# Normalised cross-attention with residual, then a gated feed-forward with scaled weights

A Trainium2 kernel in raw Bass, and a series of changes to it. Each change is traced through the code, then its result is given.

The kernel handles the batches one by one in a software-pipelined attention phase, then runs a tiled feed-forward over all tokens. The sync queue loads most inputs and stores results, the tensor engine multiplies into eight PSUM banks, the vector and scalar engines evacuate and normalise, and gpsimd computes reciprocal roots, scales probabilities and forms most of the low fp16 halves. Normalised activations are split into fp16 high and low parts, transposed by DMA, all but the last batch into `turned`, and placed in `xT` for the feed-forward. Each engine has its own instruction block, and counting semaphores order every hand-over between engines. PSUM banks and several SBUF regions serve different phases in turn.

## The inputs

The reference program's inputs, by name, type and shape:

~~~text
x: float32 [16, 128, 1024]
ctx_4096: float32 [16, 128, 1024]
L0_xattn_Wq: float32 [128, 128]
L0_xattn_bq: float32 [128]
L0_xattn_Wk: float32 [128, 128]
L0_xattn_bk: float32 [128]
L0_xattn_Wv: float32 [128, 128]
L0_xattn_bv: float32 [128]
L0_xattn_Wo: float32 [128, 128]
L0_xattn_bo: float32 [128]
L0_ffn_w1: int32 [22016, 64]
L0_ffn_s1: float32 [44032]
L0_ffn_w2: int32 [22016, 64]
L0_ffn_s2: float32 [44032]
L0_ffn_w3: int32 [22016, 64]
L0_ffn_s3: float32 [44032]
~~~

## The kernel

This version passes the check below. Parts that the changes do not touch are left out, as marked.

~~~python
import concourse.bass as bass
from concourse import mybir
from contextlib import ExitStack
def kernel_body(nc, x, ctx_in, wq, bq, wk, bk, wv, bv, wo, bo, w1, s1, w2, s2, w3, s3, out):
    fp32, fp16, i32 = mybir.dt.float32, mybir.dt.float16, mybir.dt.int32
    ALU, ACT, AX = mybir.AluOpType, mybir.ActivationFunctionType, mybir.AxisListType
    B, D, L = x.shape
    P = 128
    H = 8
    LH = L // H
    HH = H // 2
    HL = HH * LH
    G = 64
    F = w1.shape[0] * 2 * G // L
    NT = -(-F // P)
    LAST = F - (NT - 1) * P
    K = L // P
    T = B * D
    TW = 512
    TS = T // TW
    TOK = TW // P
    YG = TOK * L // 512
    GT = TS * YG
    ROWG = F // G
    MB = L // (2 * P)
    EPS = 1e-5
    SCALE = float(LH) ** -0.5
    XS = 10
    WS = 11
    HSH = 13
    TINY = 2.0 ** -40
    LAG = YG + 1
    WARM = 48
    with ExitStack() as stack:
        def sb(name, shape, dt):
            return stack.enter_context(nc.sbuf_tensor(name, shape, dt))
        def sem(name):
            return stack.enter_context(nc.semaphore(name))
# ... lines 39 to 81 left out
        def part(n, count, dt=fp32):
            view = shared[:, n * L:(n + count) * L]
            return view if dt is fp32 else view.bitcast(dt)
        ctx = [part(0, 1), part(1, 1)]
        vbuf = [part(2, 1), part(3, 1)]
        xn, qT, kT, prob, wop, x2 = (part(n, 1) for n in range(4, 10))
        x2_16 = xT[:, B - 1].rearrange("p h k s -> p (h k s)")
        turned = xT[:, B - 2].rearrange("p h k s -> p (h k s)")
        x2_16_last = part(1, 1, fp16)
        w_nat = part(9, 1)
# ... lines 92 to 95 left out
        w13 = [w13_even[:, :], part(6, 2, fp16)]
        w2T = [part(8, 1, fp16), part(9, 1, fp16)]
        def w13_at(slot, which, half):
            o = (2 * which + half) * L
            return w13[slot][:, o:o + L]
        def w2_at(slot, half, odd):
            return w2T[slot][:, half * L:(half + 1) * L].rearrange("p (m r c) -> p r m c", m=MB, r=2)[:, odd]
        bank = [stack.enter_context(nc.psum_tensor(f"bank{n}", [P, 512], fp32)) for n in range(8)]
        q_ps, k_ps, v_ps, s_ps = bank[0:2], bank[2:4], bank[4:6], bank[6:8]
        wop_ps, y_ps = bank[4:6], bank[2:4]
        a_ps, b_ps, o_ps, end_ps = [bank[0], bank[2]], [bank[1], bank[3]], bank[4:6], bank[6:8]
        s_scales = sem("s_scales")
        s_proj_in = sem("s_proj_in")
        s_bias_in = sem("s_bias_in")
        s_ident = sem("s_ident")
        s_projT = sem("s_projT")
        s_proj = sem("s_proj")
        s_bias = sem("s_bias")
        s_smax = sem("s_smax")
# ... lines 115 to 123 left out
        s_q, s_k, s_v = sem("s_q"), sem("s_k"), sem("s_v")
        s_qe, s_ke, s_ve = sem("s_qe"), sem("s_ke"), sem("s_ve")
        s_score = sem("s_score")
        s_nmax = sem("s_nmax")
# ... lines 128 to 149 left out
        def after(eng, s, count):
            if not (type(count) is int and count <= 0):
                eng.wait_ge(s, count)
        def num(at):
            return 2 * at[0] + at[1]
        def nxt(at):
            return (at[0], 1) if at[1] == 0 else (at[0] + 1, 0)
        def prv(at):
            return (at[0], 0) if at[1] == 1 else (at[0] - 1, 1)
        END = ((NT - 1) // 2, 1)
        def ups(n):
            return min(GT, n * 4 // 3)
        def ends(n):
            return max(0, (n - LAG) * 4 // 3)
        def is_end(at):
            return type(at[0]) is int and at == END
        def mat(at, m):
            if is_end(at) and m == 2:
                return 3 * NT - 2, 0, (3 * NT - 2) // 2
            return 3 * num(at) + m, (3 * at[1] + m) % 2, 3 * at[0] + (3 * at[1] + m) // 2
# ... lines 170 to 172 left out
        block = stack.enter_context(nc.Block())
        @block.sync
        def _(sp):
            def load_batch(at):
                b = num(at)
                after(sp, s_mv1, b - 1)
                sp.dma_start(acc[:, bass.ds(b, 1), :], x[bass.ds(b, 1)].rearrange("b s l -> s b l")).then_inc(x_in[at[1]], 16)
                after(sp, s_v, 2 * (b - 1))
                sp.dma_start(ctx[at[1]], ctx_in[bass.ds(b, 1)].rearrange("b s l -> s (b l)")).then_inc(c_in[at[1]], 16)
            def load_weights(at, m):
                n, slot, _ = mat(at, m)
                i = num(at)
                dst = raw[:, slot, :]
                after(sp, s_unp, n - 1)
                if m < 2:
                    src = w1_rows if m == 0 else w3_rows
                    d = dst[:, 0:K * G].rearrange("p (c j) -> p c j", c=K)
                    half = K // 2
                    if is_end(at):
                        for rows, w in ((d[0:LAST], w3_rows), (d[LAST:P], w1_rows)):
                            sp.dma_start(rows, w[i * P:F]).then_inc(raw_in[slot], 16)
                    else:
                        for c in (0, half):
                            sp.dma_start(d[:, c:c + half, :], src[bass.ds(i * P, P), c:c + half, :]).then_inc(raw_in[slot], 16)
                else:
                    d = dst.rearrange("p (m r j) -> p m r j", m=MB, r=3)
                    first = ROWG // 2 + i
                    sp.dma_start(d[:, :, 0:1, :], w2_rows[:, :, bass.ds(i, 1), :]).then_inc(raw_in[slot], 16)
                    if is_end(at):
                        sp.dma_start(d[:, :, 1:2, :], w2_rows[:, :, first:first + 1, :]).then_inc(raw_in[slot], 16)
                    else:
                        sp.dma_start(d[:, :, 1:3, :], w2_rows[:, :, bass.ds(first, 2), :]).then_inc(raw_in[slot], 16)
            load_batch((0, 0))
            with nc.allow_non_contiguous_dma(reason="biases and scales, once"):
                for row, b in ((bk_row, bk), (bq_row, bq)):
                    sp.dma_start(row[:, :], b.rearrange("(a o) -> a o", a=1).to_broadcast([P, P])).then_inc(s_bias_in, 16)
                for col, b in ((bv_col, bv), (bo_col, bo)):
                    sp.dma_start(col[:, :], b.rearrange("(o a) -> o a", a=1)).then_inc(s_bias_in, 16)
                load_batch((0, 1))
                full = (NT - 1) * P
                for s, s_sb, half in ((s1, s1_sb, slice(LAST, P)), (s3, s3_sb, slice(0, LAST))):
                    rows = s.rearrange("(h g) -> h g", g=2 * K)
                    sp.dma_start(s_sb[:, :, :], rows[0:full].rearrange("(i p) g -> p i g", p=P)).then_inc(s_scales, 16)
                    sp.dma_start(s31_sb[half, :], rows[full:F]).then_inc(s_scales, 16)
                pairs = s2.rearrange("(m p r k) -> m p r k", p=P, r=2, k=ROWG)
                for m in range(MB):
                    sp.dma_start(s2_sb[:, 2 * m:2 * m + 2, 0:ROWG], pairs[m]).then_inc(s_scales, 16)
            load_weights((0, 0), 0)
            load_weights((0, 0), 1)
            with sp.Fori(1, B // 2) as u:
                load_batch((u, 0))
                load_batch((u, 1))
            load_weights((0, 0), 2)
            with sp.Fori(0, (NT - 2) // 2) as u:
                for at in ((u, 1), (u + 1, 0)):
                    for m in range(3):
                        load_weights(at, m)
            load_weights(END, 0)
            load_weights(END, 2)
            with sp.Fori(0, B) as b:
                sp.wait_ge(s_acc_end, 2 * (b + 1))
                sp.dma_start(out[bass.ds(b, 1)].rearrange("b s l -> s b l"), acc[:, bass.ds(b, 1), :]).then_inc(s_out, 16)
            sp.wait_ge(s_out, 16 * B)
        @block.gpsimd
        def _(pool):
# ... lines 238 to 244 left out
            def gate():
                nc.gpsimd.tensor_tensor(gate_pool[:, :], neg_half[:, :], neg_half[:, :], ALU.add)
            def rstd(b, s_ln, ln, s_rstd, r, s_nb, nb, s_used):
                pool.wait_ge(s_ln, 2 * (b + 1))
                after(pool, s_used, b)
                nc.gpsimd.tensor_tensor(r[:, :], ln[:, 1:2], neg_half[:, :], ALU.pow).then_inc(s_rstd, 1)
                pool.wait_ge(s_rstd, b + 1)
                nc.gpsimd.tensor_tensor(nb[:, :], ln[:, 0:1], r[:, :], ALU.mult).then_inc(s_nb, 1)
            def rstd_1(at):
                rstd(num(at), s_ln1, ln1, s_rstd1, rstd1, s_nb1, nb1, s_xn)
            def rstd_2(at):
                rstd(num(at), s_ln2, ln2, s_rstd2, rstd2, s_nb2, nb2, s_x2)
            def scale_prob(at):
                b = num(at)
                for hf in range(2):
                    pool.wait_ge(s_rinv, 2 * b + hf + 1)
                    p = prob[:, hf * HL:(hf + 1) * HL].rearrange("p (h e) -> p h e", h=HH)
                    r = rinv[:, hf * HH:(hf + 1) * HH].unsqueeze(2).to_broadcast([P, HH, LH])
                    nc.gpsimd.tensor_tensor(p, p, r, ALU.mult).then_inc(s_prob, 1)
            def x_low(at, last=False):
                b = num(at)
                pool.wait_ge(s_xhi, b + 1)
                dst = (x2_16_last if last else x2_16)[:, L:2 * L]
                hi = (x2_16_last if last else x2_16)[:, 0:L]
                nc.gpsimd.tensor_tensor(dst, x2, hi, ALU.subtract).then_inc(s_xlo, 1)
            def att_step(at, first=False, ahead=True, first_weights=False):
                if not first:
                    rstd_2(prv(at))
                scale_prob(at)
                if first_weights:
                    split((0, 0), 2)
                if ahead:
                    rstd_1(nxt(nxt(at)))
                if not first:
                    x_low(prv(at))
            def normalise_scales():
                pool.wait_ge(s_pow, 8)
                every = slice(0, P)
                for done, (s_sb, rows, n) in enumerate((
                        (s1_sb[:, :, :], every, 0), (s3_sb[:, :, :], every, 1), (s2_sb[:, :, 0:ROWG], every, 2),
                        (s31_sb[0:LAST, :], slice(0, LAST), 1), (s31_sb[LAST:P, :], slice(LAST, P), 0))):
                    if rows != every:
                        pool.wait_ge(s_sc, done)
                    nc.gpsimd.tensor_scalar(s_sb, s_sb, winv[rows, n:n + 1], 1.0, ALU.mult, ALU.mult).then_inc(s_sc, 1)
                pool.wait_ge(s_sc, 5)
                nc.gpsimd.tensor_scalar(s2_sb[:, :, ROWG:ROWG + 1], s2_sb[:, :, ROWG - 1:ROWG], 1.0, 1.0, ALU.mult, ALU.mult).then_inc(s_sc, 1)
            def split(at, m):
                n, slot, _ = mat(at, m)
                f = q_int[:, slot, :].bitcast(fp32)
                pool.wait_ge(s_wf, n + 1)
                before, tile = ((m + 1) % 3, num(at) + m // 2) if not is_end(at) or m < 2 else (2, num(at))
                after(pool, w_in[before], 16 * tile)
                gate()
                nc.gpsimd.tensor_scalar(w_nat16[:, slot, 0, :], f, 1.0, 1.0, ALU.mult, ALU.mult).then_inc(s_whi, 1)
                pool.wait_ge(s_whi, n + 1)
                nc.gpsimd.tensor_tensor(w_nat16[:, slot, 1, :], f, w_nat16[:, slot, 0, :], ALU.subtract).then_inc(s_wlo, 1)
            def h_low(at, t):
                n = TS * num(at) + t
                o = t * TW
                pool.wait_ge(s_hhi, n + 1)
                nc.gpsimd.tensor_tensor(h_lo[at[1]][:, o:o + TW], h32[t % 2], h_hi[at[1]][:, o:o + TW],
                                        ALU.subtract).then_inc(s_hlo, 1)
            def ffn_step(at):
                for t in range(TS):
                    if t < 3 and not (t == 1 and is_end(nxt(at))):
                        split(nxt(at), t)
                    h_low(at, t)
            rstd_1((0, 0))
            rstd_1((0, 1))
            att_step((0, 0), first=True)
            att_step((0, 1))
            pool.wait_ge(s_smax, 5)
            nc.gpsimd.partition_all_reduce(smax_all[:, :], smax[:, :], P, bass.bass_isa.ReduceOp.max).then_inc(s_smax_all, 1)
            att_step((1, 0))
            normalise_scales()
            att_step((1, 1))
            att_step((2, 0))
            split((0, 0), 0)
            att_step((2, 1))
            split((0, 0), 1)
            with pool.Fori(3, B // 2 - 1) as u:
                att_step((u, 0))
                att_step((u, 1))
            last = B // 2 - 1
            att_step((last, 0), ahead=False)
            att_step((last, 1), ahead=False, first_weights=True)
            rstd_2((last, 1))
            h_low((0, 0), 0)
            x_low((last, 1), last=True)
            h_low((0, 0), 1)
            split((0, 1), 0)
            h_low((0, 0), 2)
            split((0, 1), 1)
            h_low((0, 0), 3)
            split((0, 1), 2)
            ffn_step((0, 1))
            with pool.Fori(1, NT // 2 - 1) as u:
                ffn_step((u, 0))
                ffn_step((u, 1))
            ffn_step((NT // 2 - 1, 0))
        @block.scalar
        def _(act):
            def copy_v(at):
                b = num(at)
                for hf in range(2):
                    act.wait_ge(s_v, 2 * b + hf + 1)
                    after(act, s_att, 2 * (b - 1))
                    nc.scalar.activation(vbuf[at[1]][:, hf * HL:(hf + 1) * HL], v_ps[hf][:, :], ACT.Identity,
                                         bias=bv_col[:, 0:1]).then_inc(s_ve, 1)
            def exps(at):
                b = num(at)
                for h in range(H):
                    hf, o = h // HH, (h % HH) * LH
                    if h % HH == 0:
                        act.wait_ge(s_nmax, 2 * b + hf + 1)
                        after(act, s_wop, 2 * b)
                        after(act, s_rinv, 2 * b)
                    nc.scalar.activation(prob[:, h * LH:(h + 1) * LH], s_ps[hf][:, o:o + LH], ACT.Exp,
                                         bias=nmax[:, h:h + 1], accum_out=rsum[:, h:h + 1]).then_inc(s_exp, 1)
            def copy_wop(at):
                b = num(at)
                for hf in range(2):
                    act.wait_ge(s_wop, 2 * b + hf + 1)
                    after(act, s_att, 2 * b)
                    nc.scalar.activation(wop[:, hf * HL:(hf + 1) * HL], wop_ps[hf][:, :], ACT.Copy).then_inc(s_wope, 1)
            def x_high(at, last=False):
                b = num(at)
                act.wait_ge(s_x2, b + 1)
                after(act, s_turned, 16 * b)
                dst = (x2_16_last if last else x2_16)[:, 0:L]
                nc.scalar.activation(dst, x2, ACT.Copy).then_inc(s_xhi, 1)
            def turn_x(at, dst=turned, src=x2_16):
                b = num(at)
                act.wait_ge(s_xlo, b + 1)
                after(act, s_xT, 16 * min(b, B - 2) if type(b) is int else 16 * b)
                nc.scalar.sem_inc(s_turn, 1)
                act.dma_start(dst.rearrange("p (c s) -> p c s", s=D), src, transpose=True).then_inc(s_turned, 16)
            def place_xT(at):
                b = num(at)
                act.wait_ge(s_turned, 16 * (b + 1))
                act.dma_start(xT[:, bass.ds(b, 1)].rearrange("p b h k s -> p (b h k s)"), turned).then_inc(s_xT, 16)
            def norm(b, s_nb, nb, r, dst, s_free, used, s_done):
                after(act, s_free, used)
                act.wait_ge(s_nb, b + 1)
                nc.scalar.activation(dst, acc[:, bass.ds(b, 1), :].rearrange("p a l -> p (a l)"), ACT.Identity,
                                     bias=nb[:, 0:1], scale=r[:, 0:1]).then_inc(s_done, 1)
            def norm_1(at):
                norm(num(at), s_nb1, nb1, rstd1, xn, s_q, 2 * num(at), s_xn)
            def norm_2(at):
                norm(num(at), s_nb2, nb2, rstd2, x2, s_xlo, num(at), s_x2)
            def att_step(at, first=False, second=True, ahead=True, first_weights=False):
                exps(at)
                if second:
                    turn_x(prv(prv(at)))
                copy_v(nxt(at))
                if not first:
                    norm_2(prv(at))
                copy_wop(at)
                if first_weights:
                    weight_slot((0, 0), 0)
                    weight_slot((0, 0), 1)
                if second:
                    place_xT(prv(prv(at)))
                if not first:
                    x_high(prv(at))
                if ahead:
                    norm_1(nxt(nxt(at)))
            def weight_slot(at, m):
                n, slot, _ = mat(at, m)
                i = num(at)
                if m < 2:
                    after(act, s_ab, TS * (i - 1))
                    dst = w13[at[1]][:, 2 * m * L:2 * (m + 1) * L]
                else:
                    after(act, s_y, GT * (i - 1))
                    dst = w2T[at[1]]
                act.wait_ge(s_wlo, n + 1)
                nc.scalar.sem_inc(s_turn, 1)
                act.dma_start(dst.rearrange("p (c r) -> p c r", r=P), w_nat16[:, slot, :, :].rearrange("p h l -> p (h l)"),
                              transpose=True).then_inc(w_in[m], 16)
            def silu(at, t):
                n = TS * num(at) + t
                act.wait_ge(s_ab, n + 1)
                after(act, s_h, n - 1)
                if is_end(at):
                    nc.scalar.activation(silu_sb[t % 2][0:LAST], a_ps[t % 2][LAST:P, :], ACT.Silu,
                                         scale=a_scale[LAST:P, 0:1]).then_inc(s_silu, 1)
                else:
                    nc.scalar.activation(silu_sb[t % 2], a_ps[t % 2][:, :], ACT.Silu, scale=a_scale[:, 0:1]).then_inc(s_silu, 1)
            def h_high(at, t):
                rows = slice(0, LAST if is_end(at) else P)
                act.wait_ge(s_h, TS * num(at) + t + 1)
                after(act, s_y, GT * (num(at) - 1))
                nc.scalar.activation(h_hi[at[1]][rows, t * TW:(t + 1) * TW], h32[t % 2][rows], ACT.Copy).then_inc(s_hhi, 1)
            def ffn_step(at):
                for t in range(TS):
                    silu(at, t)
                    if t == 0:
                        weight_slot(at, 2)
                    elif t < 3 and not is_end(at) and not (t == 2 and is_end(nxt(at))):
                        weight_slot(nxt(at), t - 1)
                    h_high(at, t)
            for n, w in enumerate((wk, wv, wq, wo)):
                act.dma_start(w_nat[:, n * P:(n + 1) * P], w).then_inc(s_proj_in, 16)
            act.wait_ge(s_projT, 4)
            for n in range(4):
                nc.scalar.activation(wT[:, n, :], bank[6][:, n * P:(n + 1) * P], ACT.Copy).then_inc(s_proj, 1)
            act.wait_ge(s_bias_in, 16 * 4)
            norm_1((0, 0))
            copy_v((0, 0))
            norm_1((0, 1))
            att_step((0, 0), first=True, second=False)
            att_step((0, 1), second=False)
            att_step((1, 0))
            att_step((1, 1))
            with act.Fori(2, B // 2 - 1) as u:
                att_step((u, 0))
                att_step((u, 1))
            last = B // 2 - 1
            att_step((last, 0), ahead=False, first_weights=True)
            exps((last, 1))
            turn_x((last - 1, 1))
            norm_2((last, 0))
            place_xT((last - 1, 1))
            x_high((last, 0))
            copy_wop((last, 1))
            act.wait_ge(s_pow, 8)
            silu((0, 0), 0)
            h_high((0, 0), 0)
            turn_x((last, 0))
            norm_2((last, 1))
            silu((0, 0), 1)
            x_high((last, 1), last=True)
            h_high((0, 0), 1)
            turn_x((last, 1), dst=x2_16, src=x2_16_last)
            act.wait_ge(s_att, 2 * B)
            weight_slot((0, 0), 2)
            silu((0, 0), 2)
            weight_slot((0, 1), 0)
            h_high((0, 0), 2)
            weight_slot((0, 1), 1)
            silu((0, 0), 3)
            h_high((0, 0), 3)
            ffn_step((0, 1))
            with act.Fori(1, NT // 2 - 1) as u:
                ffn_step((u, 0))
                ffn_step((u, 1))
            ffn_step((NT // 2 - 1, 0))
            ffn_step(END)
        @block.tensor
        def _(pe):
            def cols(n, w=P):
                return slice(n * w, (n + 1) * w)
            def project(at):
                b = num(at)
                pe.wait_ge(c_in[at[1]], 16 * (at[0] + 1))
                for hf in range(2):
                    after(pe, s_res, 2 * (b - 2) + hf + 1)
                    for h in range(HH):
                        mm = nc.tensor.matmul(k_ps[hf][:, cols(h)], ctx[at[1]][:, cols(hf * HH + h)], wT[:, 0, :], start=True, stop=True)
                    mm.then_inc(s_k, 1)
                for hf in range(2):
                    after(pe, s_ve, 2 * (b - 1) + hf + 1)
                    after(pe, s_wope, 2 * (b - 2) + hf + 1)
                    nc.tensor.matmul(v_ps[hf][:, :], wT[:, 1, :], ctx[at[1]][:, cols(hf, HL)], start=True, stop=True).then_inc(s_v, 1)
                pe.wait_ge(s_xn, b + 1)
                for hf in range(2):
                    for h in range(HH):
                        mm = nc.tensor.matmul(q_ps[hf][:, cols(h)], xn[:, cols(hf * HH + h)], wT[:, 2, :], start=True, stop=True)
                    mm.then_inc(s_q, 1)
            def scores(at):
                b = num(at)
                for hf in range(2):
                    pe.wait_ge(s_qe, 2 * b + hf + 1)
                    pe.wait_ge(s_ke, 2 * b + hf + 1)
                    after(pe, s_exp, H * (b - 1) + HH * (hf + 1))
                    for h in range(HH):
                        c = cols(hf * HH + h)
                        mm = nc.tensor.matmul(s_ps[hf][:, cols(h)], qT[:, c], kT[:, c], start=True, stop=True)
                    mm.then_inc(s_score, 1)
            def wo_prob(at, last):
                b = num(at)
                for hf in range(2):
                    pe.wait_ge(s_prob, 2 * b + hf + 1)
                    if not last:
                        pe.wait_ge(s_ve, 2 * (b + 1) + hf + 1)
                    for h in range(HH):
                        mm = nc.tensor.matmul(wop_ps[hf][:, cols(h)], prob[:, cols(hf * HH + h)], wT[:, 3, :], start=True, stop=True)
                    mm.then_inc(s_wop, 1)
            def attend(at, last, ps=y_ps):
                b = num(at)
                for hf in range(2):
                    pe.wait_ge(s_wope, 2 * b + hf + 1)
                    pe.wait_ge(s_ve, 2 * b + hf + 1)
                    if not last:
                        pe.wait_ge(s_ke, 2 * (b + 1) + hf + 1)
                    for h in range(HH):
                        c = cols(hf * HH + h)
                        mm = nc.tensor.matmul(ps[hf][:, cols(h)], wop[:, c], vbuf[at[1]][:, c], start=True, stop=True)
                    mm.then_inc(s_att, 1)
            def att_step(at, first=False):
                scores(at)
                project(nxt(at))
                wo_prob(at, last=False)
                attend(at, last=False)
            def product(dst, w_hi, w_lo, t, k):
                dst = dst[:, :].rearrange("p (b s) -> p b s", s=D)
                x_hi, x_lo = (xT[:, t * TOK:(t + 1) * TOK, half, k, :] for half in range(2))
                nc.tensor.matmul(dst, w_hi, x_hi, start=(k == 0), stop=False)
                nc.tensor.matmul(dst, w_hi, x_lo, start=False, stop=False)
                return nc.tensor.matmul(dst, w_lo, x_hi, start=False, stop=(k == K - 1))
            def gate_up(at, t, piece):
                n = TS * num(at) + t
                m, part_of = piece // 4, piece % 4
                dst = (a_ps, b_ps)[m][t % 2]
                if t == 0 and part_of == 0:
                    pe.wait_ge(w_in[m], 16 * (num(at) + 1))
                if piece == 0:
                    after(pe, s_h, n - 1)
                for k in range(2 * part_of, 2 * part_of + 2):
                    mm = product(dst, w13_at(at[1], m, 0)[:, cols(k)], w13_at(at[1], m, 1)[:, cols(k)], t, k)
                if piece == 7:
                    mm.then_inc(s_ab, 1)
            def down(at, t, g):
                n = GT * num(at) + YG * t + g
# ... lines 570 to 578 left out
                nc.tensor.matmul(dst, hi[:, tok], w2_at(at[1], 1, odd), start=False, stop=False)
                nc.tensor.matmul(dst, lo[:, tok], w2_at(at[1], 0, odd), start=False, stop=True).then_inc(s_y, 1)
            def gate_up_end(t, k):
                if t == 0 and k == 0:
                    pe.wait_ge(w_in[0], 16 * NT)
                if k == 0:
                    pe.wait_ge(s_h, TS * (NT - 1) + t - 1)
                mm = product(a_ps[t % 2], w13_at(1, 0, 0)[:, cols(k)], w13_at(1, 0, 1)[:, cols(k)], t, k)
                if k == K - 1:
                    mm.then_inc(s_ab, 1)
            def down_end(n):
                if n == 0:
                    pe.wait_ge(w_in[2], 16 * NT)
                if n % YG == 0:
                    pe.wait_ge(s_hlo, TS * (NT - 1) + n // YG + 1)
                after(pe, s_acc_end, n - 1)
                tok, odd = cols(n // 2), n % 2
                dst = end_ps[n % 2][:, :].rearrange("p (m c) -> p m c", m=MB)
                nc.tensor.matmul(dst, h_hi[1][:, tok], w2_at(1, 0, odd), start=True, stop=False)
                nc.tensor.matmul(dst, h_hi[1][0:LAST, tok], w2_at(1, 1, odd)[0:LAST], start=False, stop=True).then_inc(s_y_end, 1)
            def ffn_step(at):
                for t in range(TS):
                    for piece in range(8):
                        gate_up(at, t, piece)
                        down(prv(at), t, piece)
            def gate_up_all(at, t):
                pe.wait_ge(s_xT, 16 * min(TOK * (t + 1), B - 2))
                if t == TS - 1:
                    pe.wait_ge(s_turned, 16 * B)
                for piece in range(8):
                    gate_up(at, t, piece)
            pe.wait_ge(s_ident, 4)
            for n in range(WARM):
                nc.tensor.matmul(bank[7][:, cols(n % 4)], ident16[:, :], ident16[:, :], start=True, stop=True)
            pe.wait_ge(s_proj_in, 16 * 4)
            for n in range(4):
                nc.tensor.transpose(bank[6][:, cols(n)], w_nat[:, cols(n)], ident[:, :]).then_inc(s_projT, 1)
            pe.wait_ge(s_proj, 4)
            project((0, 0))
            att_step((0, 0), first=True)
            att_step((0, 1))
            with pe.Fori(1, B // 2 - 1) as u:
                att_step((u, 0))
                att_step((u, 1))
            last = B // 2 - 1
            att_step((last, 0))
            scores((last, 1))
            gate_up_all((0, 0), 0)
            wo_prob((last, 1), last=True)
            attend((last, 1), last=True, ps=bank[6:8])
            pe.wait_ge(s_res, 2 * (B - 1))
            gate_up_all((0, 0), 1)
            gate_up_all((0, 0), 2)
            gate_up_all((0, 0), 3)
            ffn_step((0, 1))
            with pe.Fori(1, NT // 2 - 1) as u:
                ffn_step((u, 0))
                ffn_step((u, 1))
            ffn_step((NT // 2 - 1, 0))
            for n in range(GT + 1):
                for piece in range(ups(n), ups(n + 1)):
                    gate_up_end(piece // YG, piece % YG)
                if n < GT:
                    down(prv(END), n // YG, n % YG)
                for group in range(ends(n), ends(n + 1)):
                    down_end(group)
        @block.vector
        def _(dve):
            def gate():
                nc.vector.memset(gate_dve[:, :], 0.0)
            def stats(b, src, st, mv, ln, s_bn, s_mv, s_ln, scale):
                gate()
                for hf in range(2):
                    nc.vector.bn_stats(st[:, hf, :], src[:, hf * 512:(hf + 1) * 512]).then_inc(s_bn, 1)
                dve.wait_ge(s_bn, 2 * (b + 1))
                gate()
                nc.vector.bn_aggr(mv[:, :], st[:, :, :]).then_inc(s_mv, 1)
                dve.wait_ge(s_mv, b + 1)
                nc.vector.tensor_scalar(ln[:, 0:1], mv[:, 0:1], -1.0, None, ALU.mult).then_inc(s_ln, 1)
                nc.vector.tensor_scalar(ln[:, 1:2], mv[:, 1:2], EPS, scale, ALU.add, ALU.mult).then_inc(s_ln, 1)
            def x_row(b):
                return acc[:, bass.ds(b, 1), :].rearrange("p a l -> p (a l)")
            def stats_1(at):
                b = num(at)
                dve.wait_ge(x_in[at[1]], 16 * (at[0] + 1))
                after(dve, s_nb1, b)
                stats(b, x_row(b), stats1, mv1, ln1, s_bn1, s_mv1, s_ln1, 1.0)
            def stats_2(at):
                b = num(at)
                dve.wait_ge(s_res, 2 * (b + 1))
                after(dve, s_nb2, b)
                stats(b, x_row(b), stats2, mv2, ln2, s_bn2, s_mv2, s_ln2, 2.0 ** (-2 * XS))
            def copy_q(at, hf):
                b = num(at)
                dve.wait_ge(s_q, 2 * b + hf + 1)
                bias = bq_row[:, :].unsqueeze(1).to_broadcast([P, HH, P])
                nc.vector.scalar_tensor_tensor(out=qT[:, hf * HL:(hf + 1) * HL].rearrange("p (h o) -> p h o", h=HH),
                                               in0=q_ps[hf][:, :].rearrange("p (h o) -> p h o", h=HH), scalar=SCALE,
                                               in1=bias, op0=ALU.mult, op1=ALU.add).then_inc(s_qe, 1)
            def copy_k(at, hf):
                b = num(at)
                dve.wait_ge(s_k, 2 * b + hf + 1)
                bias = bk_row[:, :].unsqueeze(1).to_broadcast([P, HH, P])
                nc.vector.tensor_tensor(kT[:, hf * HL:(hf + 1) * HL].rearrange("p (h o) -> p h o", h=HH),
                                        k_ps[hf][:, :].rearrange("p (h o) -> p h o", h=HH), bias, ALU.add).then_inc(s_ke, 1)
            def maxes(at):
                b = num(at)
                for hf in range(2):
                    dve.wait_ge(s_score, 2 * b + hf + 1)
                    after(dve, s_exp, H * b)
                    nc.vector.tensor_reduce(nmax[:, hf * HH:(hf + 1) * HH], s_ps[hf][:, :].rearrange("p (h e) -> p h e", h=HH),
                                            AX.X, ALU.max, negate=True).then_inc(s_nmax, 1)
            def invert(at, hf):
                b = num(at)
                dve.wait_ge(s_exp, H * b + HH * (hf + 1))
                after(dve, s_prob, 2 * b)
                nc.vector.reciprocal(rinv[:, hf * HH:(hf + 1) * HH], rsum[:, hf * HH:(hf + 1) * HH]).then_inc(s_rinv, 1)
            def residual(at, ps=y_ps):
                b = num(at)
                for hf in range(2):
                    dve.wait_ge(s_att, 2 * b + hf + 1)
                    after(dve, s_xn, b + 1)
                    xs = x_row(b)[:, hf * HL:(hf + 1) * HL]
                    nc.vector.scalar_tensor_tensor(out=xs, in0=ps[hf][:, :], scalar=bo_col[:, 0:1], in1=xs,
                                                   op0=ALU.add, op1=ALU.add).then_inc(s_res, 1)
            def att_step(at, first=False, ahead=True, between=None):
                maxes(at)
                if not first:
                    stats_2(prv(at))
                for hf in range(2):
                    invert(at, hf)
                    copy_k(nxt(at), hf)
                if ahead:
                    stats_1(nxt(nxt(at)))
                for hf in range(2):
                    copy_q(nxt(at), hf)
                if between:
                    between()
                residual(at)
# ... lines 718 to 752 left out
            def weights(at, m):
                unpack(at, m)
                scale_weights(at, m)
            def make_h(at, t):
                n = TS * num(at) + t
                dve.wait_ge(s_silu, n + 1)
                after(dve, s_hlo, n - 1)
                nc.vector.scalar_tensor_tensor(out=h32[t % 2], in0=b_ps[t % 2][:, :], scalar=h_scale[:, 0:1],
                                               in1=silu_sb[t % 2], op0=ALU.mult, op1=ALU.mult).then_inc(s_h, 1)
            def add_y(at, t, g):
                n = GT * num(at) + YG * t + g
                dve.wait_ge(s_y, n + 1)
                a = acc[:, t * TOK + g // 2, :].rearrange("p (m c r) -> p r m c", m=MB, r=2)[:, g % 2]
                y = o_ps[g % 2][:, :].rearrange("p (m c) -> p m c", m=MB)
                nc.vector.scalar_tensor_tensor(out=a, in0=y, scalar=y_scale[:, 0:1], in1=a,
                                               op0=ALU.mult, op1=ALU.add).then_inc(s_acc, 1)
            def make_h_end(t):
                n = TS * (NT - 1) + t
                dve.wait_ge(s_silu, n + 1)
                dve.wait_ge(s_hlo, n - 1)
                nc.vector.scalar_tensor_tensor(out=h32[t % 2][0:LAST], in0=a_ps[t % 2][0:LAST, :], scalar=h_scale[0:LAST, 0:1],
                                               in1=silu_sb[t % 2][0:LAST], op0=ALU.mult, op1=ALU.mult).then_inc(s_h, 1)
            def h_low_end(t):
                tok = slice(t * TW, (t + 1) * TW)
                dve.wait_ge(s_hhi, TS * (NT - 1) + t + 1)
                nc.vector.tensor_tensor(h_hi[1][LAST:P, tok], h32[t % 2][0:LAST], h_hi[1][0:LAST, tok],
                                        ALU.subtract).then_inc(s_hlo, 1)
            def add_y_end(n):
                dve.wait_ge(s_y_end, n + 1)
                a = acc[:, n // 2, :].rearrange("p (m c r) -> p r m c", m=MB, r=2)[:, n % 2]
                y = end_ps[n % 2][:, :].rearrange("p (m c) -> p m c", m=MB)
                nc.vector.scalar_tensor_tensor(out=a, in0=y, scalar=y_scale[:, 0:1], in1=a,
                                               op0=ALU.mult, op1=ALU.add).then_inc(s_acc_end, 1)
            def ffn_step(at):
                for t in range(TS):
                    if t < 3 and not (t == 1 and is_end(nxt(at))):
                        weights(nxt(at), t)
                    for g in range(YG):
                        add_y(prv(at), t, g)
                    make_h(at, t)
            def largest_scales():
                dve.wait_ge(s_scales, 16 * (4 + MB))
                for n, s_sb in enumerate((s1_sb[:, :, :], s3_sb[:, :, :])):
                    nc.vector.tensor_reduce(smax[:, n:n + 1], s_sb, AX.XY, ALU.max, apply_absolute_value=True).then_inc(s_smax, 1)
            def largest_scales_2():
                nc.vector.tensor_reduce(smax[:, 2:3], s2_sb[:, :, 0:ROWG], AX.XY, ALU.max, apply_absolute_value=True).then_inc(s_smax, 1)
                nc.vector.tensor_reduce(smax31[:, :], s31_sb[:, :], AX.X, ALU.max, apply_absolute_value=True).then_inc(s_smax31, 1)
                dve.wait_ge(s_smax31, 1)
                dve.wait_ge(s_smax, 3)
                for n, rows in ((0, slice(LAST, P)), (1, slice(0, LAST))):
                    nc.vector.tensor_tensor(smax[rows, n:n + 1], smax[rows, n:n + 1], smax31[rows, :], ALU.max).then_inc(s_smax, 1)
# ... lines 804 to 818 left out
            def scale_first():
                dve.wait_ge(s_sc, 6)
                scale_weights((0, 0), 0)
# ... lines 822 to 828 left out
            for hf in range(2):
                copy_q((0, 0), hf)
            att_step((0, 0), first=True, between=largest_scales)
            att_step((0, 1), between=largest_scales_2)
            att_step((1, 0), between=powers)
            att_step((1, 1), between=lambda: unpack((0, 0), 0))
            att_step((2, 0), between=scale_first)
            att_step((2, 1), between=lambda: weights((0, 0), 1))
            with dve.Fori(3, B // 2 - 1) as u:
                att_step((u, 0))
                att_step((u, 1))
            last = B // 2 - 1
            att_step((last, 0), ahead=False)
            maxes((last, 1))
            stats_2((last, 0))
            invert((last, 1), 0)
            invert((last, 1), 1)
            weights((0, 0), 2)
            residual((last, 1), ps=bank[6:8])
            stats_2((last, 1))
            make_h((0, 0), 0)
            weights((0, 1), 0)
            make_h((0, 0), 1)
            weights((0, 1), 1)
            make_h((0, 0), 2)
            weights((0, 1), 2)
            make_h((0, 0), 3)
            ffn_step((0, 1))
            with dve.Fori(1, NT // 2 - 1) as u:
                ffn_step((u, 0))
                ffn_step((u, 1))
            ffn_step((NT // 2 - 1, 0))
            for n in range(GT + 1):
                if n < GT:
                    add_y(prv(END), n // YG, n % YG)
                if n > 0 and ups(n) // YG > ups(n - 1) // YG:
                    h_low_end(ups(n) // YG - 1)
# ... lines 866 to 869 left out
_INS = ['x', 'ctx_4096', 'L0_xattn_Wq', 'L0_xattn_bq', 'L0_xattn_Wk', 'L0_xattn_bk', 'L0_xattn_Wv', 'L0_xattn_bv',
        'L0_xattn_Wo', 'L0_xattn_bo', 'L0_ffn_w1', 'L0_ffn_s1', 'L0_ffn_w2', 'L0_ffn_s2', 'L0_ffn_w3', 'L0_ffn_s3']
def kernel(**inputs):
    import numpy as _np
    import concourse.bacc as _bacc
    from concourse import mybir as _mybir
    from concourse.bass_utils import run_bass_kernel_spmd as _run
    nc = _bacc.Bacc("TRN2", target_bir_lowering=False, num_devices=1)
    arrays, args = {}, []
    for name in _INS:
        a = _np.ascontiguousarray(inputs[name])
        arrays[f"in_{name}_dram"] = a
        args.append(nc.dram_tensor(f"in_{name}_dram", a.shape, _mybir.dt.from_np(a.dtype), kind="ExternalInput").ap())
    shape = inputs['x'].shape
    args.append(nc.dram_tensor("out_0_dram", shape, _mybir.dt.float32, kind="ExternalOutput").ap())
# ... lines 885 to 888 left out
~~~

## The check

Each version is built for the chip and then run in the instruction-level simulator with its race detector on. The run must end, and the outputs must be finite and agree with the reference within bounds. A version can fail by a data race (a PSUM bank conflict among them), a semaphore race, a deadlock, NaN or inf, wrong values, a read of memory that it has not written, or a refusal by the build. The simulator fills memory that was never written with NaN and refuses most reads of bytes that still belong to an earlier tile.

## Change 1, to the kernel above

~~~diff
--- before.py
+++ after.py
@@ -267,12 +267,10 @@
                 dst = (x2_16_last if last else x2_16)[:, L:2 * L]
                 hi = (x2_16_last if last else x2_16)[:, 0:L]
                 nc.gpsimd.tensor_tensor(dst, x2, hi, ALU.subtract).then_inc(s_xlo, 1)
-            def att_step(at, first=False, ahead=True, first_weights=False):
+            def att_step(at, first=False, ahead=True):
                 if not first:
                     rstd_2(prv(at))
                 scale_prob(at)
-                if first_weights:
-                    split((0, 0), 2)
                 if ahead:
                     rstd_1(nxt(nxt(at)))
                 if not first:
@@ -327,10 +325,11 @@
                 att_step((u, 1))
             last = B // 2 - 1
             att_step((last, 0), ahead=False)
-            att_step((last, 1), ahead=False, first_weights=True)
+            att_step((last, 1), ahead=False)
             rstd_2((last, 1))
             h_low((0, 0), 0)
             x_low((last, 1), last=True)
+            split((0, 0), 2)
             h_low((0, 0), 1)
             split((0, 1), 0)
             h_low((0, 0), 2)
@@ -392,23 +391,21 @@
                 norm(num(at), s_nb1, nb1, rstd1, xn, s_q, 2 * num(at), s_xn)
             def norm_2(at):
                 norm(num(at), s_nb2, nb2, rstd2, x2, s_xlo, num(at), s_x2)
-            def att_step(at, first=False, second=True, ahead=True, first_weights=False):
+            def att_step(at, first=False, last=False, ahead=True, placed=True):
                 exps(at)
-                if second:
-                    turn_x(prv(prv(at)))
-                copy_v(nxt(at))
+                if not last:
+                    copy_v(nxt(at))
                 if not first:
                     norm_2(prv(at))
-                copy_wop(at)
-                if first_weights:
-                    weight_slot((0, 0), 0)
-                    weight_slot((0, 0), 1)
-                if second:
+                if placed:
                     place_xT(prv(prv(at)))
                 if not first:
                     x_high(prv(at))
+                copy_wop(at)
                 if ahead:
                     norm_1(nxt(nxt(at)))
+                if not first:
+                    turn_x(prv(at))
             def weight_slot(at, m):
                 n, slot, _ = mat(at, m)
                 i = num(at)
@@ -453,25 +450,24 @@
             norm_1((0, 0))
             copy_v((0, 0))
             norm_1((0, 1))
-            att_step((0, 0), first=True, second=False)
-            att_step((0, 1), second=False)
-            att_step((1, 0))
-            att_step((1, 1))
-            with act.Fori(2, B // 2 - 1) as u:
+            att_step((0, 0), first=True, placed=False)
+            att_step((0, 1), placed=False)
+            with act.Fori(1, B // 2 - 1) as u:
                 att_step((u, 0))
                 att_step((u, 1))
             last = B // 2 - 1
-            att_step((last, 0), ahead=False, first_weights=True)
+            weight_slot((0, 0), 0)
+            weight_slot((0, 0), 1)
+            att_step((last, 0), ahead=False)
             exps((last, 1))
-            turn_x((last - 1, 1))
             norm_2((last, 0))
             place_xT((last - 1, 1))
+            copy_wop((last, 1))
             x_high((last, 0))
-            copy_wop((last, 1))
+            turn_x((last, 0))
             act.wait_ge(s_pow, 8)
             silu((0, 0), 0)
             h_high((0, 0), 0)
-            turn_x((last, 0))
             norm_2((last, 1))
             silu((0, 0), 1)
             x_high((last, 1), last=True)
@@ -847,12 +843,12 @@
             residual((last, 1), ps=bank[6:8])
             stats_2((last, 1))
             make_h((0, 0), 0)
+            make_h((0, 0), 1)
             weights((0, 1), 0)
-            make_h((0, 0), 1)
+            make_h((0, 0), 2)
             weights((0, 1), 1)
-            make_h((0, 0), 2)
+            make_h((0, 0), 3)
             weights((0, 1), 2)
-            make_h((0, 0), 3)
             ffn_step((0, 1))
             with dve.Fori(1, NT // 2 - 1) as u:
                 ffn_step((u, 0))
~~~

The change moves `turn_x` to the end of the following batch's scalar step, and reorders `copy_wop`, the first `weight_slot` calls, `split((0, 0), 2)` and the first `make_h` calls. Two things are to be checked: whether each `turn_x` overwrites `turned` only after `place_xT` has read the previous batch, and whether the new queue orders around `split((0, 0), 2)` and `make_h` leave no cycle of waits.

In the scalar `att_step` of batch b, `place_xT(prv(prv(at)))` copies batch b-2 out of `turned`, and `turn_x(prv(at))` at the end transposes batch b-1 into it. `turn_x` waits for `s_xT` at 16*(b-1), which is 16 for each of batches 0 to b-2. The copy of batch b-1 is issued only in the next step, so no later copy can fill that count. In the tail, `place_xT((last - 1, 1))` stands before `turn_x((last, 0))`, which asks for 16*(B-2).

`split((0, 0), 2)` waits for `s_wf` at 3 and `w_in[0]` at 16. `weights((0, 0), 2)` precedes every `make_h`, and `weight_slot((0, 0), 0)` precedes the last two scalar steps. Ahead of the split, `h_low((0, 0), 0)` needs `h_high`, and `x_low((last, 1), last=True)` needs only `x_high`; both precede `weight_slot((0, 0), 2)`, the split's consumer.

`make_h((0, 0), 1)` needs `s_silu` at 2, from a `silu` before that slot. `make_h((0, 0), 2)` needs the `silu` behind it, hence this split. `make_h((0, 0), 3)` needs the `silu` behind `weight_slot((0, 1), 1)`, whose `weights((0, 1), 1)` is already ahead on vector. No wait points back.

Verdict: it passes the check.

Result: the version passed the check.

## Change 2, on top of change 1

~~~diff
--- before.py
+++ after.py
@@ -102,7 +102,7 @@
             return w2T[slot][:, half * L:(half + 1) * L].rearrange("p (m r c) -> p r m c", m=MB, r=2)[:, odd]
         bank = [stack.enter_context(nc.psum_tensor(f"bank{n}", [P, 512], fp32)) for n in range(8)]
         q_ps, k_ps, v_ps, s_ps = bank[0:2], bank[2:4], bank[4:6], bank[6:8]
-        wop_ps, y_ps = bank[4:6], bank[2:4]
+        wop_ps, y_ps = bank[0:2], bank[2:4]
         a_ps, b_ps, o_ps, end_ps = [bank[0], bank[2]], [bank[1], bank[3]], bank[4:6], bank[6:8]
         s_scales = sem("s_scales")
         s_proj_in = sem("s_proj_in")
@@ -360,12 +360,12 @@
                         after(act, s_rinv, 2 * b)
                     nc.scalar.activation(prob[:, h * LH:(h + 1) * LH], s_ps[hf][:, o:o + LH], ACT.Exp,
                                          bias=nmax[:, h:h + 1], accum_out=rsum[:, h:h + 1]).then_inc(s_exp, 1)
-            def copy_wop(at):
+            def copy_wop(at, ps=wop_ps):
                 b = num(at)
                 for hf in range(2):
                     act.wait_ge(s_wop, 2 * b + hf + 1)
                     after(act, s_att, 2 * b)
-                    nc.scalar.activation(wop[:, hf * HL:(hf + 1) * HL], wop_ps[hf][:, :], ACT.Copy).then_inc(s_wope, 1)
+                    nc.scalar.activation(wop[:, hf * HL:(hf + 1) * HL], ps[hf][:, :], ACT.Copy).then_inc(s_wope, 1)
             def x_high(at, last=False):
                 b = num(at)
                 act.wait_ge(s_x2, b + 1)
@@ -393,12 +393,12 @@
                 norm(num(at), s_nb2, nb2, rstd2, x2, s_xlo, num(at), s_x2)
             def att_step(at, first=False, last=False, ahead=True, placed=True):
                 exps(at)
-                if not last:
-                    copy_v(nxt(at))
                 if not first:
                     norm_2(prv(at))
                 if placed:
                     place_xT(prv(prv(at)))
+                if not last:
+                    copy_v(nxt(at))
                 if not first:
                     x_high(prv(at))
                 copy_wop(at)
@@ -462,7 +462,7 @@
             exps((last, 1))
             norm_2((last, 0))
             place_xT((last - 1, 1))
-            copy_wop((last, 1))
+            copy_wop((last, 1), ps=bank[2:4])
             x_high((last, 0))
             turn_x((last, 0))
             act.wait_ge(s_pow, 8)
@@ -501,10 +501,10 @@
                     mm.then_inc(s_k, 1)
                 for hf in range(2):
                     after(pe, s_ve, 2 * (b - 1) + hf + 1)
-                    after(pe, s_wope, 2 * (b - 2) + hf + 1)
                     nc.tensor.matmul(v_ps[hf][:, :], wT[:, 1, :], ctx[at[1]][:, cols(hf, HL)], start=True, stop=True).then_inc(s_v, 1)
                 pe.wait_ge(s_xn, b + 1)
                 for hf in range(2):
+                    after(pe, s_wope, 2 * (b - 2) + hf + 1)
                     for h in range(HH):
                         mm = nc.tensor.matmul(q_ps[hf][:, cols(h)], xn[:, cols(hf * HH + h)], wT[:, 2, :], start=True, stop=True)
                     mm.then_inc(s_q, 1)
@@ -518,14 +518,14 @@
                         c = cols(hf * HH + h)
                         mm = nc.tensor.matmul(s_ps[hf][:, cols(h)], qT[:, c], kT[:, c], start=True, stop=True)
                     mm.then_inc(s_score, 1)
-            def wo_prob(at, last):
+            def wo_prob(at, last, ps=wop_ps):
                 b = num(at)
                 for hf in range(2):
                     pe.wait_ge(s_prob, 2 * b + hf + 1)
                     if not last:
-                        pe.wait_ge(s_ve, 2 * (b + 1) + hf + 1)
+                        pe.wait_ge(s_qe, 2 * (b + 1) + hf + 1)
                     for h in range(HH):
-                        mm = nc.tensor.matmul(wop_ps[hf][:, cols(h)], prob[:, cols(hf * HH + h)], wT[:, 3, :], start=True, stop=True)
+                        mm = nc.tensor.matmul(ps[hf][:, cols(h)], prob[:, cols(hf * HH + h)], wT[:, 3, :], start=True, stop=True)
                     mm.then_inc(s_wop, 1)
             def attend(at, last, ps=y_ps):
                 b = num(at)
@@ -619,10 +619,11 @@
             last = B // 2 - 1
             att_step((last, 0))
             scores((last, 1))
+            pe.wait_ge(s_wope, 2 * (B - 1))
             gate_up_all((0, 0), 0)
-            wo_prob((last, 1), last=True)
+            pe.wait_ge(s_res, 2 * (B - 1))
+            wo_prob((last, 1), last=True, ps=bank[2:4])
             attend((last, 1), last=True, ps=bank[6:8])
-            pe.wait_ge(s_res, 2 * (B - 1))
             gate_up_all((0, 0), 1)
             gate_up_all((0, 0), 2)
             gate_up_all((0, 0), 3)
~~~

The change moves `wop_ps` to the banks of `q_ps`, gives the last batch `bank[2:4]`, and adjusts the waits and the place of `copy_v`. Two things are to be checked: whether `s_qe` and `s_wope` order every read of `bank[0:2]` before its next write, and whether `bank[2:4]` passes safely from `residual` through the last `wo_prob` and `copy_wop` to `gate_up_all`.

In `bank[0:2]`, q of batch b+1 is followed by the wop product of batch b. `wo_prob` waits for `s_qe` at `2 * (b + 1) + hf + 1`, raised when `copy_q` of batch b+1 has read that half. `project` of batch b+2 waits for `s_wope` at 2*b+hf+1, raised when `copy_wop` of batch b has read it. For `project((0, 1))` the `s_wope` counts, -1 and 0, are dropped; no wop exists yet, and `scores((0, 0))` has waited for both `s_qe` halves. `s_wope` at `2 * (B - 1)` precedes `gate_up_all((0, 0), 0)`. `v_ps` keeps its `s_ve` wait.

`attend` of batch B-2 writes `bank[2:4]` after the last k has been read, by `s_ke`. `residual` then raises `s_res` to 2*(B-1), awaited before `wo_prob((last, 1), last=True, ps=bank[2:4])`. `copy_wop` reads the same banks and raises `s_wope` to 2*B. The last `attend` waits for both halves, 2*B-1 and 2*B, and writes `bank[6:8]`. `gate_up_all((0, 0), 1)` follows it on the queue. The moved `copy_v` stands behind waits on earlier batches, which do not need it, and `wo_prob` no longer asks for its `s_ve`.

Verdict: it passes the check.

Result: the version passed the check.

## Change 3, on top of change 2

~~~diff
--- before.py
+++ after.py
@@ -179,6 +179,10 @@
                 sp.dma_start(acc[:, bass.ds(b, 1), :], x[bass.ds(b, 1)].rearrange("b s l -> s b l")).then_inc(x_in[at[1]], 16)
                 after(sp, s_v, 2 * (b - 1))
                 sp.dma_start(ctx[at[1]], ctx_in[bass.ds(b, 1)].rearrange("b s l -> s (b l)")).then_inc(c_in[at[1]], 16)
+            def place_xT(at):
+                b = num(at)
+                sp.wait_ge(s_turned, 16 * (b + 1))
+                sp.dma_start(xT[:, bass.ds(b, 1)].rearrange("p b h k s -> p (b h k s)"), turned).then_inc(s_xT, 16)
             def load_weights(at, m):
                 n, slot, _ = mat(at, m)
                 i = num(at)
@@ -219,10 +223,15 @@
                     sp.dma_start(s2_sb[:, 2 * m:2 * m + 2, 0:ROWG], pairs[m]).then_inc(s_scales, 16)
             load_weights((0, 0), 0)
             load_weights((0, 0), 1)
-            with sp.Fori(1, B // 2) as u:
-                load_batch((u, 0))
-                load_batch((u, 1))
+            load_batch((1, 0))
+            load_batch((1, 1))
+            with sp.Fori(2, B // 2) as u:
+                for odd in range(2):
+                    place_xT((u - 2, odd))
+                    load_batch((u, odd))
             load_weights((0, 0), 2)
+            place_xT((B // 2 - 2, 0))
+            place_xT((B // 2 - 2, 1))
             with sp.Fori(0, (NT - 2) // 2) as u:
                 for at in ((u, 1), (u + 1, 0)):
                     for m in range(3):
@@ -271,10 +280,10 @@
                 if not first:
                     rstd_2(prv(at))
                 scale_prob(at)
+                if not first:
+                    x_low(prv(at))
                 if ahead:
                     rstd_1(nxt(nxt(at)))
-                if not first:
-                    x_low(prv(at))
             def normalise_scales():
                 pool.wait_ge(s_pow, 8)
                 every = slice(0, P)
@@ -378,10 +387,6 @@
                 after(act, s_xT, 16 * min(b, B - 2) if type(b) is int else 16 * b)
                 nc.scalar.sem_inc(s_turn, 1)
                 act.dma_start(dst.rearrange("p (c s) -> p c s", s=D), src, transpose=True).then_inc(s_turned, 16)
-            def place_xT(at):
-                b = num(at)
-                act.wait_ge(s_turned, 16 * (b + 1))
-                act.dma_start(xT[:, bass.ds(b, 1)].rearrange("p b h k s -> p (b h k s)"), turned).then_inc(s_xT, 16)
             def norm(b, s_nb, nb, r, dst, s_free, used, s_done):
                 after(act, s_free, used)
                 act.wait_ge(s_nb, b + 1)
@@ -391,12 +396,10 @@
                 norm(num(at), s_nb1, nb1, rstd1, xn, s_q, 2 * num(at), s_xn)
             def norm_2(at):
                 norm(num(at), s_nb2, nb2, rstd2, x2, s_xlo, num(at), s_x2)
-            def att_step(at, first=False, last=False, ahead=True, placed=True):
+            def att_step(at, first=False, last=False, ahead=True):
                 exps(at)
                 if not first:
                     norm_2(prv(at))
-                if placed:
-                    place_xT(prv(prv(at)))
                 if not last:
                     copy_v(nxt(at))
                 if not first:
@@ -450,8 +453,8 @@
             norm_1((0, 0))
             copy_v((0, 0))
             norm_1((0, 1))
-            att_step((0, 0), first=True, placed=False)
-            att_step((0, 1), placed=False)
+            att_step((0, 0), first=True)
+            att_step((0, 1))
             with act.Fori(1, B // 2 - 1) as u:
                 att_step((u, 0))
                 att_step((u, 1))
@@ -461,7 +464,6 @@
             att_step((last, 0), ahead=False)
             exps((last, 1))
             norm_2((last, 0))
-            place_xT((last - 1, 1))
             copy_wop((last, 1), ps=bank[2:4])
             x_high((last, 0))
             turn_x((last, 0))
~~~

The change moves `place_xT` from the scalar queue to the sync queue, interleaved with `load_batch`, and puts `x_low` before `rstd_1` on gpsimd. Two things are to be checked: whether the sync queue's waits on `s_turned`, `s_mv1` and `s_v` can always be met in their new order, and whether `s_xT` keeps `turn_x` from overwriting `turned` before its copy has landed.

On the sync queue `place_xT` of batch j, waiting for `s_turned` at 16*(j+1), stands just before `load_batch` of j+4, which waits for `s_mv1` at j+3 and `s_v` at 2*(j+3). `turn_x` of j ends scalar step j+1, behind `norm_1` of batch j+3. That row's load stands behind `place_xT` of j-1, whose `turn_x` ended step j; its `s_mv1` and `s_v` counts come from `stats_1` and `project` of j+1, in steps j-1 and j. The chain descends to batches 0 to 3, loaded before any copy. On gpsimd, `x_low` of j ahead of `rstd_1` of j+3 needs `x_high` of j, which precedes `norm_1` of j+3 on scalar.

The loop copies batches 0 to B-5 and the two calls after it B-4 and B-3, so `s_xT` ends at 16*(B-2). `turn_x` of b waits for 16*b, or 16*(B-2) at the end. `place_xT` of b is issued only once `turn_x` of b has completed, so one copy is in flight at a time and each count means that every earlier copy has landed. The last batch's `turn_x` writes `x2_16` instead.

Verdict: it passes the check.

Result: the version passed the check.
